# A change to a kernel

A Trainium2 kernel in raw Bass. Each change is traced through the code before it is run; then its result is given, and at the end why.

## The inputs

From the reference program:

~~~python
kernel_name = 'mk_gnn_ffn_d1_gnn_r8_4c4149'
~~~

The reference program's inputs, by name, type and shape:

~~~text
x: float32 [6250, 256]
src: int32 [100000]
dst: int32 [100000]
edge_weight1: float32 [100000, 1]
L0_gnn_mW1: float32 [513, 256]
L0_gnn_mb1: float32 [256]
L0_gnn_ln_g: float32 [256]
L0_gnn_ln_b: float32 [256]
L0_gnn_mW2: float32 [256, 256]
L0_gnn_mb2: float32 [256]
L0_gnn_uW1: float32 [512, 256]
L0_gnn_ub1: float32 [256]
L0_gnn_uW2: float32 [256, 256]
L0_gnn_ub2: float32 [256]
L0_ffn_router_w: float32 [8, 256]
L0_ffn_w1: float32 [8, 256, 256]
L0_ffn_b1: float32 [8, 256]
L0_ffn_w2: float32 [8, 256, 256]
L0_ffn_b2: float32 [8, 256]
~~~

## The kernel

This version passes the check below. Parts that the changes do not touch are left out, as marked.

~~~python
from contextlib import ExitStack
import concourse.bass as bass
from concourse import mybir
F32 = mybir.dt.float32
F32R = mybir.dt.float32r
BF16 = mybir.dt.bfloat16
I32 = mybir.dt.int32
U32 = mybir.dt.uint32
ALU = mybir.AluOpType
ACT = mybir.ActivationFunctionType
AX_X = mybir.AxisListType.X
ds = bass.ds
P = 128
D = 256
KC = D // P
# ... lines 16 to 31 left out
TILES = (EP * EC + (PIECE + 2 * (PACK - 1) + P - 1) * BINS) // P
GROUPS = -(-TILES // 2)
TILES = 2 * GROUPS
RING = 6
RUN = 3
LAND = 3
CHUNK = 2
CHUNKS = -(-GROUPS // CHUNK)
# ... lines 40 to 61 left out
def hold(engine, semaphore, value):
    engine.wait_ge(semaphore, value)
    engine.nop(nofuse=True)
# ... lines 65 to 68 left out
def gnn_ffn(nc, t, out):
    with ExitStack() as whole:
# ... lines 71 to 81 left out
        with ExitStack() as edges:
            kept = {
                "a_at": nc.sbuf_base,
                "a_hi": edges.enter_context(nc.sbuf_tensor("a_hi", [P, BINS, D], F32R)),
                "a_lo": edges.enter_context(nc.sbuf_tensor("a_lo", [P, BINS, D], F32R)),
                "slots": edges.enter_context(nc.sbuf_tensor("slots", [P, TILES + 2, 2], F32)),
                "w2_hi": edges.enter_context(nc.sbuf_tensor("w2_hi", [P, KC, D], F32R)),
                "w2_lo": edges.enter_context(nc.sbuf_tensor("w2_lo", [P, KC, D], F32R)),
                "iota": edges.enter_context(nc.sbuf_tensor("iota", [P, P], F32)),
                "node_no": edges.enter_context(nc.sbuf_tensor("node_no", [P, 8], F32)),
                "words_out": [edges.enter_context(nc.semaphore(f"words_out{b}")) for b in range(2)],
# ... lines 93 to 97 left out
        with ExitStack() as rest:
            def sb(name, shape, dt=F32):
                return rest.enter_context(nc.sbuf_tensor(name, shape, dt))
# ... lines 101 to 116 left out
def nodes_and_sort(nc, t, dram, node_rows, ident, kept):
    a_hi, a_lo, slots = kept["a_hi"], kept["a_lo"], kept["slots"]
    with ExitStack() as ctx:
        def sb(name, shape, dt=F32):
            return ctx.enter_context(nc.sbuf_tensor(name, shape, dt))
        used = []
        def sem(name):
            used.append(ctx.enter_context(nc.semaphore(name)))
            return used[-1]
        def psum(name):
            return ctx.enter_context(nc.psum_tensor(name, [P, 512], F32))
# ... lines 128 to 133 left out
        before = sb("before", [P, P])
# ... lines 135 to 192 left out
        size = early_sb("size", [P, BINS])
# ... lines 194 to 343 left out
        def _(sp):
            sp.wait_ge(pads_set, 3)
            for dst, name, landed in ((srci, "src", src_in), (dsti, "dst", dst_in), (wgt, "edge_weight1", wgt_in)):
                flat = t[name] if name != "edge_weight1" else t[name].rearrange("e o -> (e o)")
                for p0, p1 in ((0, 112), (112, EP - 1)):
                    sp.dma_start(dst[p0:p1, :], flat[p0 * EC:p1 * EC].rearrange("(p c) -> p c", c=EC)
                                 ).then_inc(landed, 16)
                sp.dma_start(dst[EP - 1:EP, 0:REAL], one_row(flat[(EP - 1) * EC:])).then_inc(landed, 16)
# ... lines 352 to 445 left out
        def _(act):
# ... lines 447 to 466 left out
            nc.scalar.activation(weight[:, 0:EC], wgt[:], ACT.Copy).then_inc(weights_placed, 1)
            for s, (p, k) in enumerate(stages):
# ... lines 469 to 474 left out
                nc.scalar.activation(pairs_of(weight_low, p, k), low, ACT.Copy).then_inc(low_saved, 1)
                act.wait_ge(lows_set, s + 1)
                nc.scalar.activation(sides(key[:], p, k)[1], pairs_of(key_max[:], p, k), ACT.Copy
# ... lines 478 to 480 left out
            nc.scalar.activation(by_word[:, :, :, 2].bitcast(F32R),
                                 weight[:, 0:PIECES * PIECE].rearrange("p (n e) -> p n e", e=PIECE), ACT.Copy
                                 ).then_inc(pay_part, 1)
            act.wait_ge(fields, 1)
            nc.scalar.activation(by_word[:, :, :, 1], row_int[:], ACT.Copy, bias=-1.0).then_inc(pay_ready, 1)
            act.wait_ge(fields, 2)
            nc.scalar.activation(by_word[:, :, :, 0], dst_int[:], ACT.Copy).then_inc(pay_ready, 1)
            act.wait_ge(pay_part, 1)
            nc.scalar.nop().then_inc(pay_ready, 1)
            def turned(i):
# ... lines 491 to 494 left out
                nc.scalar.activation(ht[:, k], ps_t[k].rearrange("p (c n) -> p c n", c=KC), ACT.Copy
                                     ).then_inc(ht_ready, 1)
            turned(0)
            for i in range(BINS):
# ... lines 499 to 501 left out
                nc.scalar.activation(a_hi[0:BIN, i, :], ps_a[i % 2][0:BIN, :], ACT.Copy).then_inc(a_hi_ready, 1)
            act.wait_ge(loose_in, 16)
            nc.scalar.activation(packed[:].rearrange("h (p e) w -> h p (e w)", e=PIECE - 1),
                                 loose[:, :, 1:PIECE, :].rearrange("h p e w -> h p (e w)"), ACT.Copy
                                 ).then_inc(loose_copied, 1)
            act.wait_ge(xh_part, BINS)
            nc.scalar.activation(node_rows[:].rearrange("p b f -> p (b f)"), zero[:].broadcast_to([P, BINS * XROW]),
                                 ACT.Copy)
            act.wait_ge(a_lo_ready, BINS)
            for b in range(1, BLOCKS, 2):
                n = min(P, TILES - b * P)
                act.wait_ge(by_tile_in[b], 16)
                nc.scalar.activation(words_by_tile[0:n, b],
                                     by_tile[0:n, b, :].rearrange("t (p w) -> t w p", w=WORDS)[:, 1:, :], ACT.Copy
                                     ).then_inc(words_odd, 1)
                act.wait_ge(by_tile_turned, b + 1)
                nc.scalar.activation(slots[:, b * P:b * P + n, :],
                                     ps_s[1][:, 0:2 * P].rearrange("p (w t) -> p t w", w=2)[:, 0:n, :], ACT.Copy
# ... lines 520 to 572 left out
        def _(dve):
# ... lines 574 to 777 left out
            nc.vector.tensor_copy(kept["w2_hi"][:], w2[:]).then_inc(w2_split, 1)
            dve.wait_ge(w2_split, 5)
            nc.vector.tensor_tensor(kept["w2_lo"][:], w2[:], kept["w2_hi"][:].bitcast(F32), ALU.subtract)
# ... lines 781 to 818 left out
            nc.vector.tensor_tensor(gap[:], pos[:], real_so_far[:], ALU.subtract).then_inc(packing, 1)
            dve.wait_ge(packing, 3)
            nc.vector.tensor_tensor(move[0][:], gap[:], real[:], ALU.mult).then_inc(packing, 1)
            dve.wait_ge(loose_copied, 1)
            d = 1
            step = 0
            while d < LOOSE:
                now, then = move[step % 2], move[1 - step % 2]
                done = 4 + 4 * step
                dve.wait_ge(packing, done)
                nc.vector.tensor_scalar(moves_now[:], now[:], step, 1, ALU.logical_shift_right, ALU.bitwise_and
                                        ).then_inc(packing, 1)
                dve.wait_ge(packing, done + 1)
                nc.vector.copy_predicated(
                    packed[:, 0:LOOSE - d, :],
                    moves_now[:, d:].rearrange("h (n o) -> h n o", o=1).broadcast_to([H, LOOSE - d, WORDS]),
                    packed[:, d:, :]).then_inc(packing, 1)
                nc.vector.scalar_tensor_tensor(out=then[:], in0=moves_now[:], scalar=0.0, in1=now[:],
                                               op0=ALU.is_equal, op1=ALU.mult).then_inc(packing, 1)
                dve.wait_ge(packing, done + 3)
                nc.vector.copy_predicated(then[:, 0:LOOSE - d], moves_now[:, d:], now[:, d:]).then_inc(packing, 1)
                d *= 2
                step += 1
            done = 4 + 4 * step
            nc.vector.tensor_scalar(beyond[:], pos[:], real_so_far[:, LOOSE - 1:LOOSE], None, ALU.is_gt
                                    ).then_inc(packing, 1)
            nc.vector.tensor_scalar(no_pack[:], pos[:].rearrange("h (n e) -> h n e", e=PACK)[:, :, 0],
                                    real_so_far[:, LOOSE - 1:LOOSE], None, ALU.is_gt).then_inc(packing, 1)
            dve.wait_ge(rests_spread, 3)
            nc.vector.tensor_scalar(pack_to[:], kept["iota"][0:H, 0:PACKS], pack_base[:, 0:1], None, ALU.add
                                    ).then_inc(packing, 1)
            dve.wait_ge(packing, done + 3)
            nc.vector.copy_predicated(packed[:, :, 1], beyond[:], none[:]).then_inc(packing, 1)
            dve.wait_ge(pack_consts, 3)
            nc.vector.copy_predicated(pack_to[:], no_pack[:], pack_far[:]).then_inc(packing, 1)
            dve.wait_ge(packing, done + 5)
            nc.vector.tensor_copy(pack_place[:], pack_to[:]).then_inc(pack_ready, 1)
            for b in range(0, BLOCKS, 2):
                n = min(P, TILES - b * P)
                dve.wait_ge(by_tile_in[b], 16)
                nc.vector.tensor_copy(words_by_tile[0:n, b],
                                      by_tile[0:n, b, :].rearrange("t (p w) -> t w p", w=WORDS)[:, 1:, :]
                                      ).then_inc(words_even, 1)
                dve.wait_ge(by_tile_turned, b + 1)
                nc.vector.tensor_copy(slots[:, b * P:b * P + n, :],
                                      ps_s[0][:, 0:2 * P].rearrange("p (w t) -> p t w", w=2)[:, 0:n, :]
                                      ).then_inc(slots_even, 1)
        return used
def messages(nc, dram, node_rows, ident, kept, used):
    a_hi, a_lo, slots, iota = kept["a_hi"], kept["a_lo"], kept["slots"], kept["iota"]
    w2_hi, w2_lo, node_no = kept["w2_hi"], kept["w2_lo"], kept["node_no"]
    with ExitStack() as ctx:
        def sb(name, shape, dt=F32):
            return ctx.enter_context(nc.sbuf_tensor(name, shape, dt))
        def sem(name):
            return ctx.enter_context(nc.semaphore(name))
        tile_bin = node_rows[BIN:BIN + 1].rearrange("p b f -> p (b f)")[:, 0:TABLE_P * TABLE_C].bitcast(I32)
        dst_row = sb("dst_row", [P, RING, 2], I32)
        st6 = sb("st6_m", [P, 2, 6])
        mv = sb("mv_m", [P, RING, 2, 2])
        rstd = sb("rstd_m", [P, RING, 2])
        moved = sb("moved", [P, RUN, 2])
        shift = sb("shift", [P, RING, 2])
        half = sb("half_m", [P, RUN, 2])
        onehot_t = sb("onehot_t", [P, HELD, CHUNK * 2 * P], F32R)
        landed = [sb(f"landed{r}", [P, 2, D]) for r in range(LAND)]
        rows = [sb(f"rows{r}", [P, 2, D]) for r in range(2)]
        t_hi = sb("t_hi", [P, 2, 2, KC, P], F32R)
        t_lo = sb("t_lo", [P, 2, 2, KC, P], F32R)
        msgs = [sb(f"msgs{r}", [P, 2, D]) for r in range(2)]
        rows += [sb(f"rows{r}", [P, 2, D]) for r in range(2, RING)]
        onehot = sb("onehot", [P, 3, 2, BIN])
        def psum(name, n=2, width=512):
            return [ctx.enter_context(nc.psum_tensor(f"{name}{k}", [P, width], F32)) for k in range(n)]
        ps_pre = psum("ps_pre")
        ps_rt = psum("ps_rt")
        ps_z = psum("ps_z")
        ps_agg = psum("ps_agg")
        table_in = sem("table_in")
        start = sem("start")
# ... lines 899 to 906 stand in the diff
        silu_ready = sem("silu_ready")
        tile_stats = sem("tile_stats")
        stats_ready = sem("stats_ready")
        eps_added = sem("eps_added")
        rstd_ready = sem("rstd_ready")
        mean_scaled = sem("mean_scaled")
        shift_ready = sem("shift_ready")
        norm_ready = sem("norm_ready")
        rows_turned = sem("rows_turned")
        hi_ready = sem("hi_ready")
        lo_ready = sem("lo_ready")
        z_ready = sem("z_ready")
        msg_ready = sem("msg_ready")
        part_ready = sem("part_ready")
        added = sem("added")
        block = ctx.enter_context(nc.Block())
        def pipeline(engine, step, last, turns=2):
            for n in range(2 * RING):
                step(n // RING, n % RING, lambda d: n - d >= 0)
            whole_turns = (GROUPS - 1) // (turns * RING) * turns
            with engine.Fori(2 // turns, whole_turns // turns) as j:
                for turn in range(turns):
                    for r in range(RING):
                        step(turns * j + turn if turns > 1 else j, r, lambda d: True)
            for n in range(whole_turns * RING, GROUPS + last):
                step(n // RING, n % RING, lambda d: n - d < GROUPS)
        def run_of(j, r, d):
            return RING // RUN * j + (r - d) // RUN, (r - d) % RING
        @block.sync
        def _(sp):
            sp.dma_start(tile_bin, one_row(dram["tile_bins"])).then_inc(table_in, 16)
            sp.wait_ge(kept["words_out"][0], 16)
            for c in range(CHUNKS):
                first = 2 * CHUNK * c
                last = min(first + 2 * CHUNK, TILES)
                if first < P <= last:
                    sp.wait_ge(kept["words_out"][1], 16 * (-(-TILES // P) - 1))
                if c >= HELD:
                    sp.wait_ge(a_gathered, CHUNK * (c - HELD + 1))
                size = (last - first) * P
                words = dram["tile_words"][:, first:last, :].rearrange("w t p -> w (t p)")
                sp.dma_start(onehot_t[0:BIN, c % HELD, 0:size].bitcast(F32), words[0:1, :].broadcast_to([BIN, size])
                             ).then_inc(words_in[c % HELD], 16)
                sp.dma_start(onehot_t[BIN:P, c % HELD, 0:size].bitcast(F32), words[1:3, :]
                             ).then_inc(words_in[c % HELD], 16)
            sp.wait_ge(table_in, 16)
        @block.gpsimd
        def _(pool):
            pool.sem_clear(range(used[0].num, used[-1].num + 1))
            nc.gpsimd.memset(half[:], -0.5).then_inc(start, 1)
            pool.wait_ge(start, 1)
            def step(j, r, live):
# ... lines 959 to 965 stand in the diff
                        nc.gpsimd.indirect_dma_start(
                            landed[r % LAND][:, i, :], None, dram["b_rows"],
                            bass.IndirectOffsetOnAxis(ap=dst_row[:, r, i:i + 1], axis=0)).then_inc(b_landed[r % LAND], 16)
                if live(5) and (r - 5) % RUN == 0:
                    m, s = run_of(j, r, 5)
                    ready = RUN * (m + 1)
                    hold(pool, stats_ready, min(ready, GROUPS) if isinstance(ready, int) else ready)
                    nc.gpsimd.tensor_scalar(mv[:, s:s + RUN, :, 1], mv[:, s:s + RUN, :, 1], 1.0, LN_EPS, ALU.mult,
                                            ALU.add).then_inc(eps_added, 1)
                    pool.wait_ge(eps_added, m + 1)
                    nc.gpsimd.tensor_tensor(rstd[:, s:s + RUN, :], mv[:, s:s + RUN, :, 1], half[:], ALU.pow
                                            ).then_inc(rstd_ready, 1)
            pipeline(pool, step, 5)
        @block.scalar
        def _(act):
            def place_rows(g, r, size):
                nc.scalar.activation(dst_row[:, r:r + size, :],
# ... lines 983 to 995 stand in the diff
                        act.wait_ge(shift_ready, run_of(j, r, 6)[0] + 1)
                    for i in range(2):
                        nm = nc.scalar.activation(rows[q][:, i, :], rows[q][:, i, :], ACT.Identity,
                                                  bias=shift[:, q, i:i + 1], scale=rstd[:, q, i:i + 1])
                    nm.then_inc(norm_ready, 1)
                if live(8):
                    g, k = n - 8, (r - 8) % 2
                    act.wait_ge(z_ready, g + 1)
                    nc.scalar.activation(msgs[k][:], ps_z[k][:].rearrange("p (i n) -> p i n", i=2), ACT.Silu
                                         ).then_inc(msg_ready, 1)
                if live(6):
                    g, k = n - 6, (r - 6) % 2
                    if isinstance(n, int) and n == 6:
                        act.wait_ge(kept["words_out"][0], 16)
                        act.wait_ge(kept["words_out"][1], 16 * (-(-TILES // P) - 1))
                    act.wait_ge(rows_turned, g + 1)
                    if live(6 + 2) and not live(8):
                        act.wait_ge(z_ready, g - 1)
                    nc.scalar.activation(t_hi[:, k].rearrange("p i c e -> p (i c e)"), ps_rt[k][:], ACT.Copy
# ... lines 1015 to 1034 stand in the diff
                    b = [pe.value_load(tile_bin[0:1, ds(2 * (n - 1) + i, 1)], min_val=0, max_val=BINS - 1)
                         for i in range(2)]
                    g, k = n - 1, (r - 1) % 2
# ... lines 1038 to 1052 stand in the diff
                    pe.wait_ge(norm_ready, g + 1)
                    if live(6 + 2):
                        pe.wait_ge(lo_ready, g - 1)
                    for i in range(2):
                        for c in range(KC):
                            tr = pe.transpose(ps_rt[k][:, (i * KC + c) * P:(i * KC + c + 1) * P],
                                              rows[q][:, i, c * P:(c + 1) * P], ident[:])
                    tr.then_inc(rows_turned, 1)
                if live(9):
                    g, k, q = n - 9, (r - 9) % 2, (r - 9) % RING
                    pe.wait_ge(onehot_ready, g + 1)
                    pe.wait_ge(msg_ready, g + 1)
                    if live(9 + 2):
                        pe.wait_ge(added, 2 * (g - 1))
                    for i in range(2):
                        mm = pe.matmul(ps_agg[k][0:BIN, i * D:(i + 1) * D], onehot[:, q % 3, i, :], msgs[k][:, i, :],
                                       start=True, stop=True)
                    mm.then_inc(part_ready, 1)
                if live(7):
                    g, k = n - 7, (r - 7) % 2
                    pe.wait_ge(lo_ready, g + 1)
                    if live(7 + 2):
                        pe.wait_ge(msg_ready, g - 1)
                    for i in range(2):
                        z = ps_z[k][:, i * D:(i + 1) * D]
                        for c in range(KC):
                            pe.matmul(z, t_hi[:, k, i, c, :], w2_hi[:, c, :], start=(c == 0), stop=False)
                            pe.matmul(z, t_hi[:, k, i, c, :], w2_lo[:, c, :], start=False, stop=False)
                            mm = pe.matmul(z, t_lo[:, k, i, c, :], w2_hi[:, c, :], start=False, stop=(c == KC - 1))
                    mm.then_inc(z_ready, 1)
            pipeline(pe, step, 9)
        @block.vector
        def _(dve):
            dve.wait_ge(table_in, 16)
            bin_regs = [dve.alloc_register(f"bin{k}") for k in range(4)]
            bins = {}
            def step(j, r, live):
                n = RING * j + r
                b = [bins.get(2 * (r % 2) + i) for i in range(2)]
                def add_sums(i):
                    g = n - 10
                    dve.wait_ge(part_ready, g + 1)
                    if i or live(10 + 1):
                        dve.wait_ge(added, 2 * g + i)
                    sums = node_rows[0:BIN, ds(b[i], 1), 0:D]
                    nc.vector.tensor_tensor(sums, sums, ps_agg[r % 2][0:BIN, i * D:(i + 1) * D]
                                            .rearrange("p (o f) -> p o f", o=1), ALU.add).then_inc(added, 1)
                if live(6) and (r - 6) % RUN == 0:
                    m, s = run_of(j, r, 6)
                    dve.wait_ge(rstd_ready, m + 1)
                    nc.vector.tensor_tensor(moved[:], mv[:, s:s + RUN, :, 0], rstd[:, s:s + RUN, :], ALU.mult
                                            ).then_inc(mean_scaled, 1)
                if live(0) and r % CHUNK == 0:
                    held = r // CHUNK % HELD
                    size = 2 * P * (min(CHUNK, GROUPS - n) if isinstance(n, int) else CHUNK)
                    dve.wait_ge(words_in[held], 32 * (RING // CHUNK // HELD * j + r // (CHUNK * HELD) + 1))
                    rows_of = onehot_t[0:BIN, held, 0:size]
                    nc.vector.tensor_scalar(rows_of, rows_of.bitcast(F32), node_no[0:BIN, 0:1], None, ALU.is_equal
                                            ).then_inc(onehot_t_ready, 1)
                if live(6) and (r - 6) % RUN == 0:
                    m, s = run_of(j, r, 6)
                    dve.wait_ge(mean_scaled, m + 1)
                    nc.vector.tensor_scalar(shift[:, s:s + RUN, :], moved[:], -1.0, 1.0, ALU.mult, ALU.add
                                            ).then_inc(shift_ready, 1)
                if live(10):
                    if r % 2 == 0:
                        dve.load(bin_regs, tile_bin[0:1, ds(2 * (n - 10), 4)])
                        for k in range(4):
                            bins[k] = dve.snap(bin_regs[k], min_val=0, max_val=BINS - 1)
                        b = [bins[0], bins[1]]
                    add_sums(0)
                if live(7):
                    g, q = n - 7, (r - 7) % RING
                    if live(7 + 3):
                        dve.wait_ge(part_ready, g - 3 + 1)
                    nc.vector.tensor_tensor(
                        onehot[:, q % 3],
                        iota[:, 0:BIN].rearrange("p (o n) -> p o n", o=1).broadcast_to([P, 2, BIN]),
                        slots[:, ds(2 * g, 2), 1:2].broadcast_to([P, 2, BIN]), ALU.is_equal).then_inc(onehot_ready, 1)
                if live(10):
                    add_sums(1)
                if live(2):
                    g, q = n - 2, (r - 2) % RING
                    dve.wait_ge(silu_ready, g + 1)
                    if live(2 + 1):
                        dve.wait_ge(stats_ready, g)
                    for i in range(2):
                        nc.vector.bn_stats(st6[:, i, :], rows[q][:, i, :]).then_inc(tile_stats, 1)
                if live(7):
                    g, k = n - 7, (r - 7) % 2
                    dve.wait_ge(hi_ready, g + 1)
                    if live(2):
                        dve.wait_ge(tile_stats, 2 * (n - 2) + 2)
                    nc.vector.tensor_tensor(t_lo[:, k].rearrange("p i c e -> p (i c e)"), ps_rt[k][:],
                                            t_hi[:, k].rearrange("p i c e -> p (i c e)").bitcast(F32),
                                            ALU.subtract).then_inc(lo_ready, 1)
                if live(2):
                    g, q = n - 2, (r - 2) % RING
                    if not live(7):
                        dve.wait_ge(tile_stats, 2 * g + 2)
# ... lines 1153 to 1158 stand in the diff
    E = EXPERTS
    with ExitStack() as ctx:
        def sb(name, shape, dt=F32):
            return ctx.enter_context(nc.sbuf_tensor(f"{name}_up", shape, dt))
        def sem(name):
            return ctx.enter_context(nc.semaphore(name))
        def psum(name):
            return ctx.enter_context(nc.psum_tensor(name, [P, 512], F32))
        u1b = sb("u1b", [P, KC, D])
        u2 = sb("u2", [P, KC, D])
        rw = sb("rw", [P, KC, E])
        u_row = sb("u_row", [P, R, D])
        xh_row = sb("xh_row", [P, R, D])
        agg_t = sb("agg_t", [P, TURNED, KC, BIN])
        act1 = sb("act1", [P, R, D])
        act1_t = sb("act1_t", [P, TURNED, KC, BIN])
        x1 = sb("x1", [P, R, D])
        h2_t = sb("h2_t", [P, TURNED, KC, BIN])
        st6 = sb("st6_u", [P, R, 6])
        ids = sb("ids", [P, 2, BINS])
        mv, gain = spread["mv"], spread["gain"]
        rstd = sb("rstd_u", [P, BINS])
        half = sb("half_u", [P, 2])
        blank = sb("blank", [P, E, 2, XROW])
        logits = sb("logits", [P, BINS, E])
        pcol = sb("pcol", [P, 1])
        before = sb("before_u", [P, P])
        ones = sb("ones_u", [P, P])
        real = sb("real", [P, 1])
        index = sb("index", [P, BATCH, E])
        region = sb("region", [P, BATCH, E])
        left = sb("left", [P, BATCH, E])
        work = sb("work_r", [P, BATCH, E])
        low = sb("low", [P, BATCH])
        best = sb("best", [P, 2, BINS])
        prob = sb("prob", [P, BINS, E])
        total = sb("total", [P, BINS])
        both_p = sb("both_p", [P, BINS])
        hot = [[sb(f"hot{k}_{i}", [P, BATCH, E]) for k in range(2)] for i in range(2)]
        both = [sb(f"both{i}", [P, BATCH, E]) for i in range(2)]
        earlier = sb("earlier", [P, BINS + 1, E])
        place_f = sb("place_f", [P, 2, BATCH])
        place = sb("place", [P, 2, BINS], I32)
        tri = sb("tri", [1, E, E])
        tile_k = sb("tile_k", [1, MOE_TILES, E])
        tile_256k = sb("tile_256k", [1, MOE_TILES])
        n_i = sb("n_i", [1, E], I32)
        n_f = sb("n_f", [1, E])
        gap = sb("gap", [1, E])
        upto = sb("upto", [1, E])
        tri_w = sb("tri_w", [1, E, E])
        row_f = sb("row_f", [1, MOE_TILES])
        tail = sb("tail", [1, E], I32)
        ps_at, ps_st, ps_ht, ps_v, ps_l, ps_r = (psum(f"ps_{x}") for x in ("at", "st", "ht", "v", "l", "r"))
        ps_y = [psum("ps_y0"), psum("ps_y1")]
        weights_in = sem("weights_in")
        biases_in = sem("biases_in")
        u_in = [sem(f"u_in{r}") for r in range(R)]
        xh_in = [sem(f"xh_in{r}") for r in range(R)]
        agg_turned = sem("agg_turned")
        agg_t_ready = sem("agg_t_ready")
        v_ready = sem("v_ready")
        v_added = sem("v_added")
        silu_ready = sem("silu_ready")
        act_turned = sem("act_turned")
        act_t_ready = sem("act_t_ready")
        y_ready = sem("y_ready")
        x1_ready = sem("x1_ready")
        stats_part = sem("stats_part")
        stats_ready = sem("stats_ready")
        eps_added = sem("eps_added")
        consts = sem("consts_u")
        masks = sem("masks_u")
        rstd_ready = sem("rstd_ready")
        h2_ready = sem("h2_ready")
        sum_ready = sem("sum_ready")
        h2_turned = sem("h2_turned")
        h2_t_ready = sem("h2_t_ready")
        l_ready = sem("l_ready")
        l_kept = sem("l_kept")
# ... lines 1239 to 1265 left out
        def landed(b, n):
# ... lines 1267 to 1310 left out
        def _(pool):
# ... lines 1312 to 1332 left out
            def normal(g):
                hold(pool, stats_ready, g + 2)
# ... lines 1335 to 1344 left out
            def send_second(b, i):
                if i == 0:
                    hold(pool, second_named, b + 1)
                send(BATCHES[b][0] + i, 1, second_landed)
            for n in range(STEPS):
# ... lines 1350 to 1360 left out
                for b, (s, size) in enumerate(BATCHES):
# ... lines 1362 to 1364 left out
                    if i == 0:
                        pool.wait_ge(first_named, 1)
                        hold(pool, placed, b + 1)
# ... lines 1368 to 1375 left out
            for b in (len(BATCHES) - 2, len(BATCHES) - 1):
                pool.wait_ge(first_landed[b % 2], landed(b, 2))
            pool.wait_ge(second_landed, 16 * BINS)
        @block.scalar
        def _(act):
            for n in range(STEPS):
                g = n - 9
                if due(g):
                    act.wait_ge(l_ready, g + 1)
                    nc.scalar.activation(logits[0:BIN, g, :], ps_l[0:BIN, 0:E], ACT.Copy).then_inc(l_kept, 1)
                g = n - 1
                if due(g):
# ... lines 1388 to 1390 left out
                    nc.scalar.activation(agg_t[:, g % TURNED], turned_view(ps_at), ACT.Copy).then_inc(agg_t_ready, 1)
                g = n - 4
                if due(g):
# ... lines 1394 to 1396 left out
                    nc.scalar.activation(act1_t[:, g % TURNED], turned_view(ps_st), ACT.Copy).then_inc(act_t_ready, 1)
                g = n - 8
                if due(g):
# ... lines 1400 to 1402 left out
                    nc.scalar.activation(h2_t[:, g % TURNED], turned_view(ps_ht), ACT.Copy).then_inc(h2_t_ready, 1)
                g = n - 2
                if due(g):
                    act.wait_ge(v_added, g + 1)
                    nc.scalar.activation(act1[0:BIN, g % R, :], act1[0:BIN, g % R, :], ACT.Silu
                                         ).then_inc(silu_ready, 1)
                if n == 8:
                    act.wait_ge(consts, 12)
                    nc.scalar.activation(node_rows[0:BIN, :, D:D + 1].bitcast(I32),
                                         ids[0:BIN, 0, :].rearrange("p (b o) -> p b o", o=1), ACT.Copy
                                         ).then_inc(first_named, 1)
                b = batch_at(n, SEND + BATCH)
                if b is not None:
                    s, size = BATCHES[b]
                    act.wait_ge(first_landed[b % 2], landed(b, 2))
                    nc.scalar.activation(node_rows[0:BIN, s:s + size, D:D + 1].bitcast(I32),
                                         ids[0:BIN, 1, s:s + size].rearrange("p (b o) -> p b o", o=1), ACT.Copy
                                         ).then_inc(second_named, 1)
                i = weight_at(n)
                if i is not None:
                    if i == 0:
                        act.wait_ge(w["in"], 16 * 2)
                    nc.scalar.activation(w["hi"][i % 2][:, i // 2], w["raw"][i % 2][:, i // 2], ACT.Copy
# ... lines 1426 to 1431 left out
        def _(pe):
            pe.wait_ge(weights_in, 16 * 4)
            def turn(ps, rows):
                for c in range(KC):
                    tr = pe.transpose(ps[:, c * BIN:(c + 1) * BIN], rows[:, c * P:(c + 1) * P], ident[0:BIN, 0:BIN])
# ... lines 1437 to 1441 left out
            for n in range(STEPS):
# ... lines 1443 to 1449 left out
                if due(g):
                    pe.wait_ge(silu_ready, g + 1)
# ... lines 1452 to 1491 left out
        def _(dve):
# ... lines 1493 to 1499 left out
            def pick(b, k):
                s, size = BATCHES[b]
                rows = logits[0:BIN, s:s + size, :] if k == 0 else left[0:BIN, 0:size, :]
# ... lines 1503 to 1506 left out
                then(nc.vector.tensor_reduce(top, rows, AX_X, ALU.max))
                then(nc.vector.tensor_tensor(a, rows, top.rearrange("p (b o) -> p b o", o=1)
# ... lines 1509 to 1513 left out
                if k == 0:
                    then(nc.vector.scalar_tensor_tensor(out=left[0:BIN, 0:size, :], in0=h, scalar=-FAR, in1=rows,
# ... lines 1516 to 1546 left out
            for n in range(STEPS):
# ... lines 1548 to 1567 left out
                if due(g):
                    q = g % R
                    dve.wait_ge(stats_part, g + 1)
                    hold(dve, stats_part, g + 1)
# ... lines 1572 to 1624 left out
            rows, top, p = logits[0:BIN], best[0:BIN, 0, :], prob[0:BIN]
            nc.vector.tensor_tensor(p, rows, top.rearrange("p (b o) -> p b o", o=1).broadcast_to([BIN, BINS, E]),
# ... lines 1627 to 1643 left out
def experts(nc, dram, node_rows, ident, w, shares, spread, tile_e, tile_off, out):
    E = EXPERTS
    T = MOE_TILES
    X, Y, R, F = 8, 4, 4, 8
    w_hi, w_lo = w["hi"], w["lo"]
    with ExitStack() as ctx:
        def sb(name, shape, dt=F32):
            return ctx.enter_context(nc.sbuf_tensor(name, shape, dt))
        def sem(name):
            return ctx.enter_context(nc.semaphore(name))
# ... lines 1654 to 1663 left out
        def psum(name):
            return [ctx.enter_context(nc.psum_tensor(f"{name}{k}", [P, 512], F32)) for k in range(2)]
# ... lines 1666 to 1685 left out
        def rows(n):
# ... lines 1687 to 1692 left out
        def _(sp):
# ... lines 1694 to 1702 left out
            for n in range(BINS):
# ... lines 1704 to 1706 left out
                sp.dma_start(y_back[0:rows(n), n % F, :, :], both[n, 0:rows(n)]).then_inc(y_in[n % F], 16)
        @block.gpsimd
        def _(pool):
            for k in range(T):
                hold(pool, y_kept, k + 1)
# ... lines 1712 to 1716 left out
        def _(act):
            for n in range(T + 4):
                if due(n):
# ... lines 1720 to 1722 left out
                    nc.scalar.activation(w1_hi[:, n % 2].rearrange("p c n -> p (c n)"),
                                         w_hi[0][:, ds(e, 1)].rearrange("p o c n -> p (o c n)"), ACT.Copy
# ... lines 1725 to 1728 left out
                    nc.scalar.activation(x_hi[:, n % 2].rearrange("p c n -> p (c n)"), ps_x[n % 2][:], ACT.Copy
                                         ).then_inc(x_hi_ready, 1)
                k = n - 3
                if due(k):
# ... lines 1733 to 1735 left out
                    nc.scalar.activation(g_hi[:, k % R], g[:, k % R], ACT.Copy).then_inc(g_hi_ready, 1)
# ... lines 1737 to 1750 left out
            for n in range(BINS):
                act.wait_ge(second_added, n + 1)
                act.dma_start(out[n * BIN:n * BIN + rows(n), :], node_rows[0:rows(n), n, 0:D]).then_inc(stored, 16)
            act.wait_ge(stored, 16 * BINS)
        @block.tensor
        def _(pe):
            e_of = {}
            for n in range(T + 5):
# ... lines 1759 to 1768 left out
                if due(k):
# ... lines 1770 to 1773 left out
                    for i in range(2):
                        to = ps_y[k % 2][:, i * D:(i + 1) * D]
                        rows = slice(i * P, (i + 1) * P)
                        for q in range(KC):
                            for a, b in ((g_hi, w_hi), (g_hi, w_lo), (g_lo, w_hi)):
                                mm = pe.matmul(to, a[:, k % R, q, rows],
# ... lines 1780 to 1802 left out
        def _(dve):
# ... lines 1804 to 1834 left out
            for n in range(BINS + 1):
                if n < BINS:
                    m = rows(n)
# ... lines 1838 to 1842 left out
                if last >= 0:
                    m = rows(last)
# ... lines 1845 to 1864 left out
~~~

## The check

Each version is built for the chip and then run in the instruction-level simulator with its race detector on. The run must end, and the outputs must be finite and agree with the reference within bounds. A version can fail by a data race, a semaphore race, a deadlock, NaN or inf, wrong values, a read of memory that it has not written, or a refusal by the build. The simulator fills memory that was never written with NaN and refuses most reads of bytes that still belong to an earlier tile.

## Change 1, to the kernel above

~~~diff
--- before.py
+++ after.py
@@ -899,8 +899,7 @@
         dst_ready = sem("dst_ready")
         b_landed = [sem(f"b_landed{r}") for r in range(LAND)]
         words_in = [sem(f"words_in{b}") for b in range(HELD)]
-        bits_set = sem("bits_set")
-        seeded = sem("seeded")
+        pre_ready = sem("pre_ready")
         onehot_ready = sem("onehot_ready")
         onehot_t_ready = sem("onehot_t_ready")
         a_gathered = sem("a_gathered")
@@ -959,7 +958,7 @@
                 n = RING * j + r
                 if live(0):
                     if live(LAND):
-                        hold(pool, seeded, n - LAND + 1)
+                        hold(pool, pre_ready, n - LAND + 1)
                     if r % RUN == 0:
                         hold(pool, dst_ready, run_of(j, r, 0)[0] + 1)
                     for i in range(2):
@@ -983,13 +982,8 @@
                                      slots[:, ds(2 * g, 2 * size), 0].rearrange("p (g i) -> p g i", i=2), ACT.Copy
                                      ).then_inc(dst_ready, 1)
             place_rows(0, 0, RUN)
-            act.wait_ge(bits_set, 2)
             def step(j, r, live):
                 n = RING * j + r
-                if r % RUN == 0:
-                    size = min(RUN, GROUPS - n - RUN) if isinstance(n, int) else RUN
-                    if size > 0:
-                        place_rows(n + RUN, (r + RUN) % RING, size)
                 if live(6):
                     g, q = n - 6, (r - 6) % RING
                     if (r - 6) % RUN == 0:
@@ -1015,20 +1009,16 @@
                                          ).then_inc(hi_ready, 1)
                 if live(1):
                     g, q = n - 1, (r - 1) % RING
-                    act.wait_ge(a_gathered, g + 1)
-                    nc.scalar.activation(rows[q][:].rearrange("p i f -> p (i f)"), ps_pre[q % 2][:], ACT.Silu
-                                         ).then_inc(silu_ready, 1)
-                if live(0):
-                    act.wait_ge(b_landed[r % LAND], 32 * (RING // LAND * j + r // LAND + 1))
-                    nc.scalar.activation(ps_pre[r % 2][:], landed[r % LAND][:].rearrange("p i f -> p (i f)"), ACT.Copy
-                                         ).then_inc(seeded, 1)
+                    act.wait_ge(pre_ready, g + 1)
+                    nc.scalar.activation(rows[q][:], rows[q][:], ACT.Silu).then_inc(silu_ready, 1)
+                if r % RUN == 0:
+                    size = min(RUN, GROUPS - n - RUN) if isinstance(n, int) else RUN
+                    if size > 0:
+                        place_rows(n + RUN, (r + RUN) % RING, size)
             pipeline(act, step, 8)
         @block.tensor
         def _(pe):
             pe.wait_ge(table_in, 16)
-            for k in range(2):
-                pe.matmul(ps_pre[k][:], w2_hi[:, 0, 0:P], w2_hi[:].rearrange("p c n -> p (c n)"), start=True, stop=True
-                          ).then_inc(bits_set, 1)
             def step(j, r, live):
                 n = RING * j + r
                 if live(1):
@@ -1038,15 +1028,16 @@
                     at = (r - 1) % RING
                     if at % CHUNK == 0:
                         pe.wait_ge(onehot_t_ready, RING // CHUNK * j + (r - 1) // CHUNK + 1)
-                    pe.wait_ge(seeded, g + 1)
+                    if live(1 + 2):
+                        pe.wait_ge(pre_ready, g - 1)
                     for i in range(2):
                         pre = ps_pre[k][:, i * D:(i + 1) * D]
                         e = (at % CHUNK * 2 + i) * P
                         hot = onehot_t[:, at // CHUNK % HELD, e:e + P]
                         pe.matmul(pre, hot, a_hi[:, ds(b[i], 1), :].rearrange("p o f -> p (o f)"),
-                                  start=False, stop=False, skip_group_check=True)
+                                  start=True, stop=False)
                         mm = pe.matmul(pre, hot, a_lo[:, ds(b[i], 1), :].rearrange("p o f -> p (o f)"),
-                                       start=False, stop=True, skip_group_check=True)
+                                       start=False, stop=True)
                     mm.then_inc(a_gathered, 1)
                 if live(6):
                     g, k, q = n - 6, (r - 6) % 2, (r - 6) % RING
@@ -1153,6 +1144,15 @@
                     for i in range(2):
                         ag = nc.vector.bn_aggr(mv[:, q, i, :], st6[:, i, :])
                     ag.then_inc(stats_ready, 1)
+                if live(1):
+                    g, q = n - 1, (r - 1) % RING
+                    dve.wait_ge(a_gathered, g + 1)
+                    if live(RING + 1):
+                        dve.wait_ge(rows_turned, g - RING + 1)
+                    dve.wait_ge(b_landed[q % LAND], 32 * (RING // LAND * j + (r - 1) // LAND + 1))
+                    nc.vector.tensor_tensor(rows[q][:].rearrange("p i f -> p (i f)"),
+                                            landed[q % LAND][:].rearrange("p i f -> p (i f)"), ps_pre[q % 2][:],
+                                            ALU.add).then_inc(pre_ready, 1)
             pipeline(dve, step, 10, turns=2)
 def update(nc, t, dram, node_rows, ident, w, shares, spread, tile_e, tile_off):
     R, TURNED = 4, 2
~~~

### Trace

1. The hunks, in order.
 - Hunk 1: semaphores `bits_set` and `seeded` go; `pre_ready` is created.
 - Hunk 2: pool guards reuse of `landed[r % LAND]` with `pre_ready` at `n - LAND + 1`.
 - Hunk 3: ScalarE loses its `bits_set` wait, and `place_rows` (which writes `dst_row`) leaves the start of the step.
 - Hunk 4: ScalarE loses the PSUM seed. Silu becomes in place on `rows[q]` after `pre_ready`, and `place_rows` now stands at the end.
 - Hunk 5: TensorE loses two priming matmuls into `ps_pre`. It waits for `pre_ready` `g - 1`, and the first matmul of each half has `start=True`.
 - Hunk 6: VectorE gains, at the end of a step, `rows[q] = landed[q % LAND] + ps_pre[q % 2]`, which increments `pre_ready`.

2. Names and counts. The printed uses of `bits_set` and `seeded` in this phase are all removed by the diff. `pre_ready` has one producer, one increment per group: the VectorE add for g at step n = g + 1 brings it to g + 1 = n. No other increment can meet its waits. It ends at GROUPS.

3. `landed` reuse. At n = 3 pool waits for `pre_ready` 1, so group 0 has been added before `landed[0]` is overwritten. At n = 12 it waits for 10, so group 9 is done; 9 % 3 = 0 and 12 % 3 = 0. At n = GROUPS - 1 it waits for GROUPS - 3, which is group GROUPS - 4, the same slot. Closed by `hold(pool, pre_ready, n - LAND + 1)`.

4. Arrival of `landed`. VectorE waits for `32 * (RING // LAND * j + (r - 1) // LAND + 1)`.
 - j = 0, r = 1: 32, group 0 in slot 0.
 - r = 4: 64, group 3 in slot 0.
 - j = 2, r = 0: g = 11, q = 5, slot 2, value 32 * (4 - 1 + 1) = 128. Slot 2 has had groups 2, 5, 8 and 11, four pairs of 16, which is 128.

 Could a later gather fill the count? The next gather on that slot waits for this add, so no. The Trainium skill's DMA page asks for the full count and for one semaphore per in-flight slot. Both gathers of a group share a semaphore, but the wait needs all 32, so neither can be missing.

5. `dst_row` reuse. Does moving `place_rows`, with the ScalarE `b_landed` wait gone, let it overwrite indices that a gather still reads? At n = 3, `place_rows(6, 0, 3)` overwrites slots 0 to 2, used by groups 0 to 2. Just before it `act.wait_ge(pre_ready, g + 1)` is a wait for 3. The add of group 2 followed its `b_landed` wait, and adds 0 and 1 followed theirs. At n = 12 the wait is for 12, which covers groups 9 to 11 in slots 3 to 5; the write goes to (0 + 3) % 6 = 3 to 5. At n = 0 nothing has used slots 3 to 5. In the tail `size > 0` implies n < GROUPS - 3, so `live(1)` holds. Closed by that wait standing above `place_rows`; left at the top of the step, the call would have had only `pre_ready` 2 behind it.

6. PSUM banks. TensorE writes `ps_pre[k]`, k = (r - 1) % 2. VectorE reads `ps_pre[q % 2]` with q = (r - 1) % 6, the same parity, also at r = 0 (5 is odd, -1 % 2 = 1). For g = 2 the wait is `pre_ready` 1, so group 0 has been read. For g = 11 it is 10, so group 9 has been read. Groups 0 and 1 have no earlier reader, and `live(1 + 2)` is first true at n = 3, which is g = 2. VectorE waits for `a_gathered` `g + 1`, attached to the last matmul. The skill's TensorE page states that matmuls complete in program order, so all four are in. No two engines share the bank at once.

7. Written bits. Each half is 256 fp32, 1 KiB, and both halves lie in one 2 KiB bank. Half 0: `a_hi` with `start=True`, then `a_lo` adds. Half 1: `start=True` clears the bits of the whole bank, half 0 included. Does half 0 lose data? By the skill's PSUM page only bits are cleared, and half 0 receives no later accumulation. Half 1 then adds `a_lo` on its own set bits. The first groups are thus right without the priming matmuls, and no seed depends on old bits.

8. Legality of the add. `landed` as [P, 512] F32 is in SBUF, `ps_pre` [P, 512] F32 in PSUM, the output F32 in SBUF. One PSUM input is allowed on VectorE. The widths agree: 2 * 256 = 512. ScalarE Silu takes [P, 2, 256] in and out at identical addresses, one element to one element. Space does not grow.

9. `rows[q]` overwrite. It was last used by group g - 6: bn_stats, normalisation, transpose. At n = 7, g = 6, the wait is `rows_turned` 1, so the transpose of group 0 is complete. That transpose followed `norm_ready`, which followed `shift_ready`, behind `rstd_ready` and `stats_ready`, so both normalising activations and bn_stats are behind it. `live(RING + 1)` is false for n < 7, where the slots are fresh. In the tail, when n - 1 < GROUPS, n - 7 < GROUPS too, so the wait stays.

10. Readers of `rows[q]`. Silu of g waits for `pre_ready` `g + 1`; bn_stats of g waits for `silu_ready` `g + 1`. VectorE's own add therefore reaches bn_stats through two semaphores. The neighbouring `bn_aggr` handles group n - 2 and `st6`/`mv`, disjoint from `rows[(r - 1) % 6]`.

11. Memory left over from the earlier phase. ScalarE waits for `words_out` only at n == 6, before `t_hi`, while VectorE now writes `rows2` at n = 3. Is an order lost? The former ScalarE write to `rows[q]` waited for `a_gathered`, and the new VectorE write waits for the same count. That count follows `onehot_t_ready`, `words_in` and the SP wait for `words_out[0]`. The write to `rows` is no earlier relative to those events. Addresses in the earlier phase are left out, so nothing more can be computed, and no buffer moves.

12. Deadlock, a middle step n.
 - The VectorE add needs `a_gathered` n from TensorE step n. That needs the one-hot made by VectorE at or before step n - 1 and `pre_ready` n - 2 from step n - 2.
 - TensorE step n - 1 must have ended: it needs `lo_ready` n - 7 from VectorE step n - 1, `norm_ready` n - 6 from early in ScalarE step n - 1, and `msg_ready` n - 9 from ScalarE step n - 2.
 - `rows_turned` n - 6 comes from TensorE step n - 1.
 - The gather of n - 1 needs `pre_ready` n - 3 and `dst_ready` from ScalarE step n - 4 or earlier.
 - Among VectorE's earlier waits in step n, `silu_ready` n - 1 and `hi_ready` n - 6 are both from ScalarE step n - 1, whose `pre_ready` n - 1 came from VectorE step n - 1. `part_ready` n - 9 is from TensorE step n - 1. `rstd_ready` is from pool step n - 1, needing `stats_ready` n - 3 from VectorE step n - 2.

 Every edge points to an earlier step or an earlier point, so there is no cycle.

13. Ends. At n = 0 ScalarE places groups 3 to 5, and pool has 0 to 2 from `place_rows(0, 0, RUN)`. Gather 0 is at n = 0; at n = 1: matmul 0, add 0, Silu 0. At n = GROUPS the last add uses group GROUPS - 1; VectorE runs to GROUPS + 9, so it is reached, and TensorE and ScalarE reach GROUPS + 8 and GROUPS + 7.

14. Values. The result is a_hi part + a_lo part + b in fp32, the same sum as before in another order of rounding.

15. Weighing. No fault stands. The riskiest access is the moved `dst_row` overwrite, closed by `act.wait_ge(pre_ready, g + 1)` above it together with VectorE's `b_landed` wait. The forecast is that the version passes, with a small remainder for the unprinted lines.

Verdict before the run: it passes the check (chance of passing: 93 in 100).

### Result

The version passed the check. It also gave the right result on a Trainium2 chip.

## Why change 1 passed

A near version failed with a data race:

~~~text
RaceCondition: Single-core race (core 0)
WRITE(dst_row) without proper synchronization with prior op READ(dst_row) that updates b_landed2 to 16, but this WRITE only waited on b_landed2 >= 0.
Prior Instruction I-4751 :  PL DMACopy out=[dt.float32@landed2_set:[[512, 128], [1, 256]]] in=[dt.float32@b_rows_set:[[256, 6300], [1, 256]], dt.int32@dst_row_set+4:[[12, 128], [1, 1]], R[Pool_last_index_4749]] queue=qPoolDynamic mode=Copy oob_is_err=True cce_op=AluOpType.bypass single_packet=False ant_dge_precooked=False  update:S[b_landed2]+=16
[cut]
~~~

From that version to this one:

~~~diff
--- before.py
+++ after.py
@@ -985,8 +985,4 @@
             def step(j, r, live):
                 n = RING * j + r
-                if r % RUN == 0:
-                    size = min(RUN, GROUPS - n - RUN) if isinstance(n, int) else RUN
-                    if size > 0:
-                        place_rows(n + RUN, (r + RUN) % RING, size)
                 if live(6):
                     g, q = n - 6, (r - 6) % RING
@@ -1016,4 +1012,8 @@
                     act.wait_ge(pre_ready, g + 1)
                     nc.scalar.activation(rows[q][:], rows[q][:], ACT.Silu).then_inc(silu_ready, 1)
+                if r % RUN == 0:
+                    size = min(RUN, GROUPS - n - RUN) if isinstance(n, int) else RUN
+                    if size > 0:
+                        place_rows(n + RUN, (r + RUN) % RING, size)
             pipeline(act, step, 8)
         @block.tensor
~~~

The easiest place to break was the reuse of `dst_row`. `place_rows(n + RUN, (r + RUN) % RING, size)` overwrites three slots of gather indices, and the change removes ScalarE's own wait on `b_landed`, which used to cover them.

The near version called it at the top of the step. At n = 3 ScalarE had then waited only for `pre_ready` 2, the adds of groups 0 and 1. The write goes to slots 0 to 2, and nothing covered group 2. The message shows this pair: a read at `dst_row_set+4`, which is slot 2, i = 0 (2 * 2 + 0), updating `b_landed2` to 16, while the write had "only waited on b_landed2 >= 0".

Here the call stands below `act.wait_ge(pre_ready, g + 1)`, which at n = 3 waits for 3. VectorE increments `pre_ready` only after `dve.wait_ge(b_landed[q % LAND], ...)`, so both gathers of group 2 have completed.

The rule, that an index row may be rewritten only after the gather reading it has completed, comes from the message and matches the DMA page's advice to wait for the full increment.

The fresh accumulation also holds: by the PSUM page, the second half's `start=True` clears bits and no data, and the first half has finished accumulating.

The trace in hindsight. The forecast was right. Step 5 decided it: it named the moved `dst_row` write, and its aside that a call at the top of the step would have had only `pre_ready` 2 is what the near version's run shows. Step 1 is false in "Hunk 5: TensorE loses two priming matmuls": those lines leave in hunk 4; hunk 5 holds the new `pre_ready` wait and the `start=True` matmuls. No conclusion rests on it. Step 11 argued from the unchanged `a_gathered` wait and could not check the left-out addresses of the earlier phase; the pass shows no race there in the simulator, and the chip run gave the right result. The deadlock walk in step 12 recounts correctly, and the pass agrees.

To carry over. When a change replaces an engine's direct wait on gather completion by a wait relayed through another engine, check that each overwrite of the index rows stands after the relayed wait that covers the last gather of the run being overwritten.
